# A change to a kernel

A Trainium2 kernel in Tile for eight cores. Each change is traced through the code before it is run; then its result is given, and at the end why.

## The reference

~~~python
import numpy as np
import jax
import jax.numpy as jnp
def _softmax(x, axis=-1):
    return jax.nn.softmax(x, axis=axis)
def _gelu(x):
    return jax.nn.gelu(x, approximate=True)
def _silu(x):
    return jax.nn.silu(x)
def _sigmoid(x):
    return jax.nn.sigmoid(x)
def _layernorm(x, axis=-1, eps=1e-05):
    m = jnp.mean(x, axis=axis, keepdims=True)
    v = jnp.var(x, axis=axis, keepdims=True)
    return (x - m) / jnp.sqrt(v + eps)
def _scatter_add(tgt, idx, src, axis=0):
    return tgt.at[idx].add(src)
def _segment_sum(src, seg, n):
    return jax.ops.segment_sum(src, seg, n)
kernel_name = 'mk_seq_postln_d1_jaxref_r8_d1ba2f'
def setup_float32(seed: int=0):
    np.random.seed(seed)
    _w = jnp.asarray
    def _L0_attn_setup():
        import jax, jax.numpy as jnp
        import numpy as np
        HIDDEN = 512
        NUM_HEADS = 32
        HEAD_DIM = HIDDEN // NUM_HEADS
        def _fp8_roundtrip(x):
            return x.astype(jnp.float8_e4m3fn).astype(jnp.float32)
        key = jax.random.key(0)
        ks = jax.random.split(key, 10)
        B, S = (2, 512)
        hidden_states = jax.random.normal(ks[0], (B, S, HIDDEN), dtype=jnp.float32)
        scale = 0.02
        def lin(kw, kb):
            w = jax.random.normal(kw, (HIDDEN, HIDDEN), dtype=jnp.float32) * scale
            b = jax.random.normal(kb, (HIDDEN,), dtype=jnp.float32) * scale
            return (w, b)
        wq, bq = lin(ks[1], ks[2])
        wk, bk = lin(ks[3], ks[4])
        wv, bv = lin(ks[5], ks[6])
        wl, bl = lin(ks[7], ks[8])
        wq, bq = (_fp8_roundtrip(wq), _fp8_roundtrip(bq))
        wk, bk = (_fp8_roundtrip(wk), _fp8_roundtrip(bk))
        wv, bv = (_fp8_roundtrip(wv), _fp8_roundtrip(bv))
        return {'hidden_states': hidden_states, 'wq': wq, 'bq': bq, 'wk': wk, 'bk': bk, 'wv': wv, 'bv': bv, 'wl': wl, 'bl': bl}
    _L0_attn_in = _L0_attn_setup()
    def _L0_ffn_setup():
        import jax, jax.numpy as jnp
        import numpy as np
        import math
        B, S, IN, OUT = (4, 256, 512, 512)
        E, R, K = (8, 64, 128)
        SCALE = 64.0 / 64.0
        MULTIPLIER = 1.0
        key = jax.random.key(0)
        ks = jax.random.split(key, 6)
        return {'x': jax.random.normal(ks[0], (B, S, IN), jnp.float32), 'W_org': jax.random.normal(ks[1], (OUT, IN), jnp.float32) * 0.02, 'lora_down': jax.random.normal(ks[2], (E, IN, R), jnp.float32) * 0.02, 'lora_up': jax.random.normal(ks[3], (E, R, OUT), jnp.float32) * 0.02, 'lora_keys': jax.random.normal(ks[4], (E, K), jnp.float32), 'Wq': jax.random.normal(ks[5], (K, IN), jnp.float32) * 0.02}
    _L0_ffn_in = _L0_ffn_setup()
    _d = {'L0_attn_hidden_states': _L0_attn_in['hidden_states'], 'L0_attn_wq': _L0_attn_in['wq'], 'L0_attn_bq': _L0_attn_in['bq'], 'L0_attn_wk': _L0_attn_in['wk'], 'L0_attn_bk': _L0_attn_in['bk'], 'L0_attn_wv': _L0_attn_in['wv'], 'L0_attn_bv': _L0_attn_in['bv'], 'L0_attn_wl': _L0_attn_in['wl'], 'L0_attn_bl': _L0_attn_in['bl'], 'L0_ffn_W_org': _L0_ffn_in['W_org'], 'L0_ffn_lora_down': _L0_ffn_in['lora_down'], 'L0_ffn_lora_up': _L0_ffn_in['lora_up'], 'L0_ffn_lora_keys': _L0_ffn_in['lora_keys'], 'L0_ffn_Wq': _L0_ffn_in['Wq']}
    _x0 = _d['L0_attn_hidden_states']
    _d['L0_attn_hidden_states'] = jax.random.normal(jax.random.fold_in(jax.random.key(0), 1), (4, 256, 512), dtype=_x0.dtype)
    del _x0
    return _d
def reference_float32(L0_attn_hidden_states, L0_attn_wq, L0_attn_bq, L0_attn_wk, L0_attn_bk, L0_attn_wv, L0_attn_bv, L0_attn_wl, L0_attn_bl, L0_ffn_W_org, L0_ffn_lora_down, L0_ffn_lora_up, L0_ffn_lora_keys, L0_ffn_Wq):
    def _L0_attn_ref(hidden_states, wq, bq, wk, bk, wv, bv, wl, bl):
        import jax, jax.numpy as jnp
        import numpy as np
        HIDDEN = 512
        NUM_HEADS = 32
        HEAD_DIM = HIDDEN // NUM_HEADS
        def _fp8_roundtrip(x):
            return x.astype(jnp.float8_e4m3fn).astype(jnp.float32)
        B, S, E = hidden_states.shape
        H, D = (NUM_HEADS, HEAD_DIM)
        q = (hidden_states @ wq.T + bq).reshape(B, S, H, D)
        k = (hidden_states @ wk.T + bk).reshape(B, S, H, D)
        v = (hidden_states @ wv.T + bv).reshape(B, S, H, D)
        latent = hidden_states @ wl.T + bl
        scores = jnp.einsum('bshd,bstd->bsht', q, k) / np.sqrt(D).astype(np.float32)
        probs = jax.nn.softmax(scores, axis=-1)
        context = jnp.einsum('bsht,bstd->bshd', probs, v).reshape(B, S, E)
        return context
    def _L0_ffn_ref(x, W_org, lora_down, lora_up, lora_keys, Wq):
        import jax, jax.numpy as jnp
        import numpy as np
        import math
        B, S, IN, OUT = (4, 256, 512, 512)
        E, R, K = (8, 64, 128)
        SCALE = 64.0 / 64.0
        MULTIPLIER = 1.0
        base = jnp.einsum('bsi,oi->bso', x, W_org)
        q = jnp.einsum('bi,ki->bk', x.mean(axis=1), Wq)
        scores = jnp.einsum('bk,ek->be', q, lora_keys) / math.sqrt(K)
        coeffs = jax.nn.softmax(scores, axis=-1)
        h = jnp.einsum('bsi,eir->bser', x, lora_down)
        delta = jnp.einsum('be,bser,ero->bso', coeffs, h, lora_up)
        return base + delta * (SCALE * MULTIPLIER)
    x = L0_attn_hidden_states
    x = _layernorm(x + _L0_attn_ref(x, L0_attn_wq, L0_attn_bq, L0_attn_wk, L0_attn_bk, L0_attn_wv, L0_attn_bv, L0_attn_wl, L0_attn_bl), axis=-1)
    x = _layernorm(x + _L0_ffn_ref(x, L0_ffn_W_org, L0_ffn_lora_down, L0_ffn_lora_up, L0_ffn_lora_keys, L0_ffn_Wq), axis=-1)
    return x
_drawn_inputs = setup_float32
def setup_float32(seed=0):
    import zlib
    import numpy as np
    out = dict(_drawn_inputs(seed))
    spreads = {}
    factors = {'L0_attn_wq': 3.133,
     'L0_attn_bq': 8.0,
     'L0_attn_wk': 2.825,
     'L0_attn_bk': 8.0,
     'L0_attn_bv': 8.0,
     'L0_ffn_lora_keys': 8.0,
     'L0_ffn_Wq': 8.0}
    for name, (base, spread) in spreads.items():
        noise = np.random.default_rng([zlib.crc32(name.encode()), seed]).standard_normal(out[name].shape)
        drawn = base * np.exp(spread * noise) if base else spread * noise
        out[name] = jnp.asarray(drawn.astype(out[name].dtype))
    for name, factor in factors.items():
        out[name] = (out[name] * factor).astype(out[name].dtype)
    return out
def setup_inputs():
    return {k: jnp.asarray(v).astype(jnp.bfloat16) for k, v in setup_float32(0).items()}
def reference(**inputs):
    out = reference_float32(**{k: v.astype(jnp.float32) for k, v in inputs.items()})
    return jax.tree.map(lambda v: v.astype(jnp.bfloat16), out)
~~~

## The kernel

This version passes the check below.

~~~python
from contextlib import ExitStack
from itertools import product
import concourse.bass as bass
import concourse.tile as tile
from concourse import mybir
from concourse.libnrt import get_dma_mask_from_physical, logical_to_physical_core_id
from concourse.masks import make_identity
BF = mybir.dt.bfloat16
F32 = mybir.dt.float32
ACT = mybir.ActivationFunctionType
ALU = mybir.AluOpType
AX = mybir.AxisListType
ET = mybir.EngineType
MESH = ("core_a", "core_b")
EPS = 1e-5
def input_shard_spec():
    return {"L0_attn_hidden_states": (MESH, "hbm", None)}
def _route(arm, rank):
    node = arm.logical - arm.logical % 8 + rank
    phys = logical_to_physical_core_id(node)
    return phys % 8, arm.pa.rid, get_dma_mask_from_physical(arm.pa.phys, phys)
def kernel(tc: tile.TileContext, ins: dict, outs: list) -> None:
    nc = tc.nc
    x_d = ins["L0_attn_hidden_states"][:].flatten_outer_dims()
    w_d = ins["L0_attn_wq"][:].rearrange("(p c) i -> p c i", c=4)
    wo_d = ins["L0_ffn_W_org"][:]
    down_d = ins["L0_ffn_lora_down"][:]
    up_d = ins["L0_ffn_lora_up"][:]
    keys_d = ins["L0_ffn_lora_keys"][:]
    fq_d = ins["L0_ffn_Wq"][:]
    out_d = outs[0][:].flatten_outer_dims()
    with tc.sbuf_pool(name="sb", bufs=1) as sb, tc.psum_pool(name="ps", bufs=1) as psp:
        keep = [psp.tile([128, 512], F32, name="bank%d" % b) for b in range(4)]
        early = tc.psum_pool(name="early", bufs=1)
        pool = early.__enter__()
        bank = [pool.tile([128, 512], F32, name="early%d" % b)[:] for b in range(4)]
        bank += [b[:] for b in keep]
        half = [b.bitcast(BF) for b in bank]
        recv = sb.tile([128, 8], F32, name="recv")
        gath = [sb.tile([128, 512], BF, name="gath%d" % r) for r in range(8)]
        mine = sb.tile([128, 512], BF, name="mine")
        coll = tc.collective(
            replica_groups=[list(range(8))],
            shared_outs=[recv[:]] + [g[:] for g in gath[1:]],
            sems=8,
        )
        order = tc.manual_schedule(engines={ET.PE, ET.Activation, ET.DVE, ET.SP, ET.Pool})
        with order, ExitStack() as stack:
            x = sb.tile([128, 512], BF, name="x")
            w0 = sb.tile([128, 4, 512], BF, name="w0")
            wt = {j: sb.tile([128, 4, 512], BF, name="wt%d" % j) for j in (1, 2)}
            wz = sb.tile([128, 512], BF, name="wz")
            nc.vector.memset(wz[:], 0.0)
            bias = [sb.tile([128, 512], BF, name="bias%d" % j) for j in range(3)]
            for j in range(3):
                nc.vector.memset(bias[j][:], 0.0)
            center = sb.tile([128, 128], BF, name="center")
            nc.vector.memset(center[:], -1.0 / 512.0)
            ident = sb.tile([128, 128], BF, name="ident")
            make_identity(nc, ident[:])
            nc.sync.dma_start(out=x[:], in_=x_d)
            for c in (slice(0, 1), slice(1, 2), slice(2, 4)):
                nc.sync.dma_start(out=w0[:, c], in_=w_d[:, c])
            nc.scalar.preload_act_table_set("natural_log_exp_and_others")
            for j, c in enumerate("qkv"):
                nc.gpsimd.dma_start(out=bias[j][0:1, :], in_=ins["L0_attn_b" + c][:].unsqueeze(0))
            fq = sb.tile([128, 512], BF, name="fq")
            keys = sb.tile([8, 128], BF, name="keys")
            wo = sb.tile([128, 4, 512], BF, name="wo")
            down = sb.tile([128, 8, 4, 64], BF, name="down")
            up = sb.tile([128, 4, 512], BF, name="up")
            for j, c in ((1, "k"), (2, "v")):
                nc.sync.dma_start_transpose(out=wt[j][:], in_=ins["L0_attn_w" + c][:])
            for c in range(4):
                nc.sync.dma_start(out=wo[:, c], in_=wo_d[c * 128 : c * 128 + 128])
            nc.sync.dma_start(out=fq[:], in_=fq_d)
            nc.sync.dma_start(out=keys[:], in_=keys_d)
            for e in (slice(0, 4), slice(4, 8)):
                nc.sync.dma_start(
                    out=down[:, e].rearrange("p e c r -> p e (c r)"),
                    in_=down_d[e].rearrange("e (p c) r -> p e (c r)", c=4),
                )
            for c in (slice(0, 2), slice(2, 4)):
                nc.sync.dma_start(
                    out=up[:, c],
                    in_=up_d.rearrange("e r o -> (e r) o").rearrange("(c p) o -> p c o", p=128)[:, c],
                )
            eps = sb.tile([128, 1], F32, name="eps")
            nc.vector.memset(eps[:], EPS)
            V = sb.tile([128, 32, 19], BF, name="V")
            nc.vector.memset(V[:, :, 16:17], 1.0)
            pmask = sb.tile([128, 2], F32, name="pmask")
            nc.vector.tensor_reduce(
                out=pmask[:],
                in_=ident[:].rearrange("p (a par d) -> p par a d", par=2, d=16),
                axis=AX.XY,
                op=ALU.add,
            )
            def vcopy(out, in_):
                nc.vector.tensor_copy(out=out, in_=in_)
            def acopy(out, in_):
                nc.scalar.copy(out=out, in_=in_)
            def busy(b, n, cols=512):
                for _ in range(n):
                    nc.tensor.matmul(
                        bank[b][:, 0:cols], lhsT=wz[:, 0:128], rhs=wz[:, 0:cols],
                        start=True, stop=True,
                    )
            PS = {(0, 0): 4, (0, 1): 5, (1, 0): 6, (1, 1): 7, (2, 0): 0, (2, 1): 1}
            TB = {(0, 0): 0, (0, 1): 2, (1, 0): 0, (1, 1): 2, (2, 0): 0, (2, 1): 2}
            ps = {
                key: bank[b][:, 0:256].rearrange("p (c n) -> p c n", c=2) for key, b in PS.items()
            }
            def bias_mm(j, hf, start):
                nc.tensor.matmul(
                    ps[j, hf],
                    lhsT=ident[:, 0:1].to_broadcast([128, 128]),
                    rhs=bias[j][:].rearrange("p (q c) -> p c q", c=4)[:, hf * 2 : hf * 2 + 2],
                    start=start,
                    stop=not start,
                )
            busy(7, 32, 64)
            xT = sb.tile([128, 4, 128], BF, name="xT")
            xTj = sb.tile([128, 4, 128], BF, name="xTj")
            hx = [half[b][:, 0:512].rearrange("p (c n) -> p c n", c=4) for b in range(8)]
            for ic in range(4):
                nc.tensor.transpose(
                    hx[4 + ic // 2][:, ic % 2, :], x[:, ic * 128 : (ic + 1) * 128], ident[:]
                )
            vcopy(xT[:, 0:2], hx[4][:, 0:2])
            acopy(xT[:, 2:4], hx[5][:, 0:2])
            for ic in range(4):
                nc.gpsimd.tensor_copy(
                    out=xTj[:, ic].rearrange("p (j tb r) -> p j tb r", j=4, tb=4),
                    in_=xT[:, ic].rearrange("p (tb j r) -> p j tb r", tb=4, j=4),
                )
            wT = {}
            def trans_w(j, hf):
                for g in range(8):
                        k, ic = (g // 4, g % 4) if hf == 0 else (g % 2, g // 2)
                        hb = half[TB[j, hf] + ic // 2].rearrange("p (i k m) -> p i k m", i=4, k=2)
                        nc.tensor.transpose(
                            hb[:, ic % 2, k, :],
                            w0[:, hf * 2 + k, ic * 128 : (ic + 1) * 128],
                            ident[:],
                        )
                wT[j, hf] = sb.tile([128, 4, 2, 128], BF, name="wT%d%d" % (j, hf))
            def evac_w(j, hf, part, eng=None):
                b = TB[j, hf] + part
                (eng or (vcopy, acopy)[part])(
                    wT[j, hf][:, part * 2 : part * 2 + 2].rearrange("p i k m -> p (i k m)"),
                    half[b][:, 0:512],
                )
            hd = [sb.tile([128, 32, 16], BF, name="hd%d" % j) for j in range(2)]
            def proj_mm(j, hf, first=False, last=True, ics=range(4)):
                for ic in ics:
                    nc.tensor.matmul(
                        ps[j, hf],
                        lhsT=(xTj if j == 2 else xT)[:, ic, :],
                        rhs=wT[j, hf][:, ic] if j == 0 else wt[j][:, ic].rearrange(
                            "p (q c) -> p c q", c=4
                        )[:, hf * 2 : hf * 2 + 2],
                        start=first and ic == 0,
                        stop=last and ic == 3,
                    )
            def proj_hd(j, hf):
                if j < 2:
                    out = hd[j][:, :, hf * 8 : hf * 8 + 8].rearrange("p t (c q) -> p c q t", c=2)
                else:
                    out = V[:, :, 0:16].rearrange("p t (q c) -> p c q t", c=4)
                    out = out[:, hf * 2 : hf * 2 + 2]
                high = half[PS[j, hf]][:, 1:512:2]
                nc.vector.transpose(
                    out=out, in_=high.rearrange("p (c h q) -> p c q h", c=2, q=4)
                )
            def dT(j, jj, b, k):
                nc.tensor.transpose(
                    hx[b][:, k, :],
                    hd[j][:, jj * 8 : jj * 8 + 8, :].rearrange("p t d -> p (t d)"),
                    ident[:],
                )
            trans_w(0, 0)
            evac_w(0, 0, 0)
            evac_w(0, 0, 1)
            busy(7, 1, 256)
            busy(7, 1, 64)
            trans_w(0, 1)
            evac_w(0, 1, 0, acopy)
            evac_w(0, 1, 1, vcopy)
            proj_mm(0, 0, first=True, last=False)
            bias_mm(0, 0, False)
            proj_hd(0, 0)
            proj_mm(0, 1, first=True, last=False)
            bias_mm(0, 1, False)
            proj_hd(0, 1)
            bias_mm(1, 0, True)
            proj_mm(1, 0)
            proj_hd(1, 0)
            bias_mm(1, 1, True)
            proj_mm(1, 1)
            proj_hd(1, 1)
            qs = sb.tile([128, 4, 4, 2, 32], BF, name="qs")
            hq = [hx[4 + g][:, 0:2].rearrange("p j (tb h) -> p j tb h", tb=4) for g in range(2)]
            for jj in range(4):
                dT(0, jj, 4 + jj // 2, jj % 2)
            for e in range(2):
                nc.vector.tensor_scalar(
                    out=qs[:, 0:2, :, e], in0=hq[0], scalar1=pmask[:, e : e + 1], scalar2=None,
                    op0=ALU.mult,
                )
                nc.scalar.activation(
                    qs[:, 2:4, :, e], hq[1], ACT.Copy, scale=pmask[:, e : e + 1]
                )
            ks = sb.tile([128, 4, 128], BF, name="ks")
            bias_mm(2, 0, True)
            for jj in range(4):
                dT(1, jj, 6 + jj // 2, jj % 2)
            vcopy(ks[:, 0:2], hx[6][:, 0:2])
            acopy(ks[:, 2:4], hx[7][:, 0:2])
            proj_mm(2, 0)
            proj_hd(2, 0)
            vh = V[:, :, 0:16].rearrange("p t (q g c) -> p g t q c", g=2, c=2)
            vs = sb.tile([128, 32, 4], F32, name="vs")
            nc.gpsimd.tensor_tensor(out=vs[:], in0=vh[:, 0, :, :, 0], in1=vh[:, 0, :, :, 1], op=ALU.add)
            nc.gpsimd.tensor_tensor(
                out=vs[:, :, 0:2], in0=vs[:, :, 0:2], in1=vs[:, :, 2:4], op=ALU.add
            )
            nc.gpsimd.tensor_tensor(
                out=V[:, :, 17:18], in0=vs[:, :, 0:1], in1=vs[:, :, 1:2], op=ALU.add
            )
            skip = sb.tile([128, 512], BF, name="skip")
            xsum = sb.tile([128, 1], F32, name="xsum")
            nc.scalar.activation(skip[:], x[:], ACT.Copy, accum_out=xsum[:])
            raws = sb.tile([128, 3, 33], BF, name="raws")
            rinv = sb.tile([128, 33], BF, name="rinv")
            nc.gpsimd.memset(raws[:, :, 32:33], 0.0)
            nc.gpsimd.memset(rinv[:, 32:33], 1.0)
            nc.gpsimd.tensor_copy(out=raws[:, 1, 32:33], in_=xsum[:])
            S = [bank[4 + rg] for rg in range(4)]
            for rg2, j, tb, rg1 in product(range(2), range(4), range(4), range(2)):
                rg = rg2 * 2 + rg1
                p, c = tb % 2 * 64, tb // 2 * 128 + j * 32
                nc.tensor.matmul(
                    S[rg][p : p + 64, c : c + 32],
                    lhsT=qs[rg * 32 : rg * 32 + 32, j, tb],
                    rhs=ks[rg * 32 : rg * 32 + 32, j, tb * 32 : tb * 32 + 32],
                    start=j == 0 and tb < 2,
                    stop=False,
                    skip_group_check=True,
                )
            nm = sb.tile([128, 4, 8], BF, name="nm")
            P = [sb.tile([128, 2, 128], BF, name="P%d" % rg) for rg in range(4)]
            PT = sb.tile([128, 4, 2, 128], BF, name="PT")
            def neg_max(rg):
                nc.vector.tensor_reduce(
                    out=nm[:, rg, :],
                    in_=S[rg][:, 0:256].rearrange("p (s t) -> p s t", t=32),
                    axis=AX.X,
                    op=ALU.max,
                    negate=True,
                )
            def sub_max(rg, act=True):
                nc.tensor.matmul(
                    S[rg][:, 0:256],
                    lhsT=ident[:],
                    rhs=nm[:, rg, :].unsqueeze(2).to_broadcast([128, 8, 32]),
                    start=False,
                    stop=True,
                    skip_group_check=True,
                )
                if act:
                    exp_p(rg)
            def exp_p(rg):
                nc.scalar.activation(
                    P[rg][:].rearrange("p b m -> p (b m)"), S[rg][:, 0:256], ACT.Exp, scale=0.25
                )
            def trans_p(rg):
                for e in range(2):
                    nc.tensor.transpose(hx[4 + rg][:, e, :], P[rg][:, e, :], ident[:])
            def context(rg):
                for e in range(2):
                    for tb in range(4):
                        for j in range(4):
                            a = rg * 2 + e
                            nc.tensor.matmul(
                                O[tb * 32 : tb * 32 + 32, j, a * 64 : a * 64 + 19],
                                lhsT=PT[j * 32 : j * 32 + 32, rg, tb // 2].rearrange(
                                    "p (g h) -> p g h", g=4
                                )[:, tb % 2 * 2 + e],
                                rhs=V[j * 32 : j * 32 + 32, tb * 8 + a, :],
                                start=True,
                                stop=True,
                            )
            bias_mm(2, 1, True)
            proj_mm(2, 1, ics=range(2))
            for rg in range(4):
                neg_max(rg)
                sub_max(rg)
                if rg < 2:
                    proj_mm(2, 1, ics=(rg + 2,))
            trans_p(0)
            trans_p(1)
            proj_hd(2, 1)
            with nc.allow_low_precision(reason="sums of eight bfloat16 values"):
                nc.vector.tensor_reduce(
                    out=V[:, :, 18:19], in_=vh[:, 1], axis=AX.XY, op=ALU.add
                )
            early.__exit__(None, None, None)
            mid = tc.psum_pool(name="mid", bufs=1)
            O = mid.__enter__().tile([128, 4, 512], F32, name="O")
            vcopy(PT[:, 0], hx[4][:, 0:2])
            trans_p(2)
            vcopy(PT[:, 1], hx[5][:, 0:2])
            acopy(PT[:, 2], hx[6][:, 0:2])
            trans_p(3)
            vcopy(PT[:, 3], hx[7][:, 0:2])
            for rg in range(4):
                context(rg)
            cc = stack.enter_context(coll)
            sem_x, sem_g = cc.sems[0], cc.sems
            kps = bank[5][:, 256:272]
            for k in range(4):
                nc.tensor.matmul(
                    kps[:, k * 4 : k * 4 + 4],
                    lhsT=keys[:],
                    rhs=ident[0:8, (k // 2 + k) % 2 : 8 : 2],
                    start=True,
                    stop=True,
                )
            keysT = sb.tile([128, 2, 2, 4], BF, name="keysT")
            nc.scalar.activation(
                keysT[:].rearrange("p k m c -> p (k m c)"), kps, ACT.Copy,
                scale=128.0**-0.5 / 256.0,
            )
            oh = [slice(0, 256), slice(256, 512)]
            Y = [keep[2 + hf][:, 0:256] for hf in range(2)]
            def trans_wo(c):
                b, col = WO[c]
                for oc in range(4):
                    nc.tensor.transpose(
                        half[b][:, col + oc * 128 : col + oc * 128 + 128], wo[:, oc, c::4], ident[:]
                    )
            def evac_wo(c, copy):
                b, col = WO[c]
                copy(woT[:, c], half[b][:, col : col + 512])
            WO = {0: (4, 0), 1: (4, 512), 2: (5, 0), 3: (0, 0)}
            for hf in range(2):
                nc.tensor.matmul(
                    Y[hf], lhsT=ident[:], rhs=x[:, oh[hf]], start=True, stop=False
                )
            woT = sb.tile([128, 4, 512], BF, name="woT")
            gps = keep[1][:, 320:384].rearrange("p (c e) -> p c e", c=4)
            gT = sb.tile([128, 4, 16], BF, name="gT")
            for c in range(4):
                nc.tensor.matmul(
                    gps[:, c, :],
                    lhsT=fq[:, c::4],
                    rhs=keysT[:].rearrange("p k m c -> p (k m c)"),
                    start=True,
                    stop=True,
                )
            acopy(gT[:], gps)
            trans_wo(0)
            trans_wo(1)
            evac_wo(0, acopy)
            evac_wo(1, acopy)
            high = O[:].rearrange("p j (a d) -> p (j a) d", d=64).bitcast(BF)[:, :, 1:38:2]
            raw = sb.tile([128, 16, 32], BF, name="raw")
            for ds in (slice(16, 19), slice(0, 8), slice(8, 16)):
                nc.vector.transpose(
                    out=raws[:, :, 0:32] if ds.start == 16 else raw[:, ds],
                    in_=high[:, :, ds].rearrange("p a d -> p d a"),
                )
                if ds.start == 0:
                    with nc.allow_low_precision(reason="the context is rounded to bfloat16"):
                        nc.vector.reciprocal(rinv[:, 0:32], raws[:, 0, 0:32])
            mid.__exit__(None, None, None)
            ctx = sb.tile([128, 32, 16], BF, name="ctx")
            late = tc.psum_pool(name="late", bufs=1)
            pool = late.__enter__()
            bank = [pool.tile([128, 512], F32, name="late%d" % b)[:] for b in range(4)]
            bank += [b[:] for b in keep]
            half = [b.bitcast(BF) for b in bank]
            hx = [h[:, 0:512].rearrange("p (c n) -> p c n", c=4) for h in half]
            gcp = keep[1][:, 400:464].rearrange("p (c e) -> p c e", c=4)
            gc = sb.tile([128, 4, 16], BF, name="gc")
            st = sb.tile([128, 2, 6], F32, name="sta")
            YT = [bank[2 + q][:, 0:256].rearrange("p (c n) -> p c n", c=2) for q in range(2)]
            nc.tensor.matmul(gcp, lhsT=ident[:], rhs=gT[:], start=True, stop=False)
            for c in range(4):
                nc.tensor.matmul(
                    gcp,
                    lhsT=center[:],
                    rhs=gT[:, c : c + 1, :].to_broadcast([128, 4, 16]),
                    start=False,
                    stop=c == 3,
                )
            def normalize(engine, ds, hf):
                hs = slice(hf * 16, hf * 16 + 16)
                engine.tensor_tensor(
                    out=ctx[:, hs, ds].rearrange("p h d -> p d h"),
                    in0=raw[:, ds, hs],
                    in1=rinv[:, hs].unsqueeze(1).to_broadcast([128, ds.stop - ds.start, 16]),
                    op=ALU.mult,
                )
            def y_mm(hf):
                nc.tensor.matmul(
                    Y[hf], lhsT=ident[:], rhs=ctx[:].rearrange("p h d -> p (h d)")[:, oh[hf]], start=False, stop=True
                )
            def yt_mm(c, res):
                src = x[:] if res else ctx[:].rearrange("p h d -> p (h d)")
                nc.tensor.matmul(
                    YT[c // 2][:, c % 2], lhsT=src[:, c::4], rhs=ident[:],
                    start=res and c % 2 == 0, stop=False, skip_group_check=True,
                )
            yt_mm(0, True)
            yt_mm(1, True)
            yt_mm(2, True)
            normalize(nc.gpsimd, slice(0, 4), 0)
            normalize(nc.vector, slice(4, 16), 0)
            y_mm(0)
            normalize(nc.gpsimd, slice(0, 4), 1)
            normalize(nc.vector, slice(4, 16), 1)
            yt_mm(3, True)
            y_mm(1)
            negm = sb.tile([128, 1], BF, name="negm")
            negj = sb.tile([128, 2, 33], F32, name="negj")
            with nc.allow_low_precision(reason="the mean enters a bfloat16 matmul"):
                nc.vector.tensor_tensor_reduce(
                    out=negj[:],
                    in0=raws[:, 1:3],
                    in1=rinv[:].unsqueeze(1).to_broadcast([128, 2, 33]),
                    scale=-1.0 / 512.0,
                    scalar=0.0,
                    op0=ALU.mult,
                    op1=ALU.add,
                    accum_out=negm[:],
                )
            ycT = sb.tile([128, 4, 128], BF, name="ycT")
            for q in range(2):
                yt_mm(q * 2, False)
                yt_mm(q * 2 + 1, False)
                nc.tensor.matmul(
                    YT[q],
                    lhsT=negm[:].to_broadcast([128, 128]),
                    rhs=ident[:].unsqueeze(1).to_broadcast([128, 2, 128]),
                    start=False,
                    stop=True,
                    skip_group_check=True,
                )
            acopy(gc[:], gcp)
            acopy(ycT[:, 0:2], YT[0])
            acopy(ycT[:, 2:4], YT[1])
            trans_wo(2)
            trans_wo(3)
            for hf in range(2):
                nc.vector.bn_stats(out=st[:, hf, :], in_=keep[2 + hf][:, 0:256])
            mv = sb.tile([128, 2], F32, name="mva")
            nc.vector.bn_aggr(out=mv[:], in_=st[:])
            lv = sb.tile([128, 2], F32, name="lv")
            r = sb.tile([128, 1], BF, name="r")
            nc.scalar.activation(lv[:, 0:1], mv[:, 1:2], ACT.Ln, bias=eps[:])
            nc.scalar.activation(r[:], lv[:, 0:1], ACT.Exp, scale=-0.5)
            yg = bank[0][:, 256:272]
            ygs = sb.tile([128, 16], BF, name="ygs")
            sc = bank[1][:, 256:272]
            part = sb.tile([128, 8], F32, name="part")
            h = sb.tile([128, 512], BF, name="h")
            def down_mm(hf, ics):
                for ic in ics:
                    nc.tensor.matmul(
                        bank[2 + hf][:, 0:256].rearrange("p (e r) -> p e r", e=4),
                        lhsT=ycT[:, ic, :],
                        rhs=down[:, hf * 4 : hf * 4 + 4, ic, :],
                        start=ic == 0,
                        stop=ic == 3,
                    )
                if ic == 3:
                    acopy(h[:, hf * 256 : hf * 256 + 256], bank[2 + hf][:, 0:256])
            for c in range(4):
                nc.tensor.matmul(yg, lhsT=ycT[:, c], rhs=gc[:, c], start=c == 0, stop=c == 3)
            vcopy(ygs[:], yg)
            down_mm(0, range(3))
            nc.tensor.matmul(
                sc, lhsT=r[:].to_broadcast([128, 128]), rhs=ygs[:], start=True, stop=True
            )
            down_mm(0, (3,))
            down_mm(1, range(4))
            evac_wo(2, vcopy)
            vcopy(part[0:64, :], sc[0:64, 0:8])
            acopy(part[64:128, :], sc[64:128, 8:16])
            eps2 = sb.tile([128, 1], F32, name="eps2")
            nc.vector.tensor_scalar(
                out=eps2[:], in0=mv[:, 1:2], scalar1=EPS, scalar2=EPS, op0=ALU.add, op1=ALU.mult
            )
            evac_wo(3, vcopy)
            n_x = None
            for arm in tc.SwitchCoreId([ET.Pool], n=128):
                pid, rid, mask = _route(arm, (arm.logical % 8) ^ 1)
                mask &= -mask
                n_x = bin(mask).count("1")
                cc.remote_dma(
                    recv[:], part[:], remote_sem=sem_x, pid=pid, routing_id=rid, dma_engine_mask=mask
                )
            cc.wait_inc(sem_x, n_x, acquire=[recv[:]])
            tot = sb.tile([128, 8], F32, name="tot")
            gm = sb.tile([128, 1], F32, name="gm")
            nc.vector.tensor_tensor_reduce(
                out=tot[:], in0=part[:], in1=recv[:], scale=-1.0, scalar=3.0e38,
                op0=ALU.add, op1=ALU.min, accum_out=gm[:],
            )
            ge = sb.tile([128, 8], F32, name="ge")
            gs = sb.tile([128, 1], F32, name="gs")
            nc.scalar.activation(ge[:], tot[:], ACT.Exp, bias=gm[:], scale=-1.0, accum_out=gs[:])
            hb = [hx[b][:, 0, :] for b in (4, 5, 0, 1)]
            def base_mm(ic, hf):
                nc.tensor.matmul(
                    Y[hf],
                    lhsT=ycT[:, ic, :],
                    rhs=woT[:, ic, oh[hf]],
                    start=False,
                    stop=False,
                    skip_group_check=True,
                )
            def trans_h(c):
                nc.tensor.transpose(hb[c], h[:, c * 128 : c * 128 + 128], ident[:])
            base_mm(0, 0)
            base_mm(0, 1)
            trans_h(0)
            trans_h(1)
            base_mm(1, 0)
            base_mm(1, 1)
            trans_h(2)
            trans_h(3)
            base_mm(2, 0)
            base_mm(3, 0)
            base_mm(2, 1)
            base_mm(3, 1)
            cf = sb.tile([128, 4], F32, name="cf")
            nc.vector.reciprocal(gs[:], gs[:])
            nc.scalar.activation(cf[:], ge[:, 0:4], ACT.Copy, scale=gs[:])
            hT = [sb.tile([128, 128], BF, name="hT%d" % c) for c in range(4)]
            for c in (0, 2):
                nc.vector.tensor_scalar(
                    out=hT[c][:],
                    in0=hb[c],
                    scalar1=ge[:, c : c + 1],
                    scalar2=gs[:],
                    op0=ALU.mult,
                    op1=ALU.mult,
                )
                nc.scalar.activation(
                    hT[c + 1][:], hb[c + 1], ACT.Copy, scale=cf[:, c + 1 : c + 2]
                )
            st2 = sb.tile([128, 2, 6], F32, name="stb")
            def up_mm(c, hf):
                nc.tensor.matmul(
                    Y[hf],
                    lhsT=hT[c][:],
                    rhs=up[:, c, oh[hf]],
                    start=False,
                    stop=c == 3,
                    skip_group_check=True,
                )
            for c, hf in ((0, 0), (0, 1), (1, 0), (2, 0), (3, 0), (1, 1), (2, 1), (3, 1)):
                up_mm(c, hf)
            ubf = sb.tile([128, 512], BF, name="ubf")
            for hf in range(2):
                nc.vector.bn_stats(out=st2[:, hf, :], in_=keep[2 + hf][:, 0:256])
            acopy(ubf[:, oh[0]], Y[0])
            mv2 = sb.tile([128, 2], F32, name="mvb")
            nc.vector.bn_aggr(out=mv2[:], in_=st2[:])
            r2 = sb.tile([128, 1], F32, name="r2")
            vcopy(ubf[:, oh[1]], Y[1])
            nc.scalar.activation(lv[:, 1:2], mv2[:, 1:2], ACT.Ln, bias=eps2[:])
            nc.scalar.activation(r2[:], lv[:, 1:2], ACT.Exp, scale=-0.5)
            nc.vector.tensor_scalar(
                out=mine[:],
                in0=ubf[:],
                scalar1=mv2[:, 0:1],
                scalar2=r2[:],
                op0=ALU.subtract,
                op1=ALU.mult,
            )
            for arm in tc.SwitchCoreId([ET.Pool, ET.SP, ET.Activation], n=128):
                rk = arm.logical % 8
                if rk:
                    if rk % 2 == 0:
                        nc.gpsimd.tensor_copy(out=mine[0:1, 0:1], in_=mine[0:1, 0:1])
                    pid, rid, mask = _route(arm, 0)
                    cc.remote_dma(
                        gath[rk][:], mine[:], remote_sem=sem_g[rk], pid=pid, routing_id=rid,
                        dma_engine_mask=mask,
                    )
                else:
                    nc.sync.dma_start(out=out_d[0:128, :], in_=mine[:])
                    for k, s in enumerate((1, 3, 5, 4, 7, 2, 6)):
                        src = logical_to_physical_core_id(arm.logical + s)
                        n = bin(get_dma_mask_from_physical(src, arm.pa.phys)).count("1")
                        cc.wait_inc(sem_g[s], n, acquire=[gath[s][:]])
                        q = nc.scalar if k in (1, 3) else nc.sync
                        q.dma_start(out=out_d[s * 128 : (s + 1) * 128, :], in_=gath[s][:])
            late.__exit__(None, None, None)
~~~

## The check

Each version is built for the chip and then run in the instruction-level simulator with its race detector on. The run must end, and the outputs must be finite and agree with the reference within bounds. A version can fail by a data race, a semaphore race, a deadlock, NaN or inf, wrong values, a read of memory that it has not written, or a refusal by the build. The simulator fills memory that was never written with NaN and refuses most reads of bytes that still belong to an earlier tile. Tile gives a tile its slot at its first write; tiles of one tag take their slots in the order in which the code first writes them, while other ready work may be reordered; a deadlock over slots is found when the kernel is built. The race detector takes semaphore waits and drains, with what follows from them, as order. Queue order serves between TensorE's matmuls and transposes, except in the row-tile case below; on another engine it does not order a compute instruction's write after an earlier compute instruction's read, whatever the distance. It also counts as data races, when nothing orders them, two engines on one PSUM bank and 32-partition quadrant, reads included; two matmuls from different row tiles of one tiling mode into one bank and quadrant; and two Pool instructions in which different Q7 cores both read or both write the same 16 partitions, the cores being counted from each operand's start partition. A wait on an engine's compute instruction covers its earlier compute instructions. Most reads of SBUF or PSUM bytes last written under another tensor's name are refused, padding included.

## Change 1, to the kernel above

~~~diff
--- before.py
+++ after.py
@@ -37,11 +37,12 @@
         bank += [b[:] for b in keep]
         half = [b.bitcast(BF) for b in bank]
         recv = sb.tile([128, 8], F32, name="recv")
-        gath = [sb.tile([128, 512], BF, name="gath%d" % r) for r in range(8)]
-        mine = sb.tile([128, 512], BF, name="mine")
+        raw_half = [sb.tile([128, 256], BF, name="rawhalf%d" % r) for r in range(8)]
+        gath = [sb.tile([128, 516], BF, name="gath%d" % r) for r in range(8)]
+        mine = gath[0]
         coll = tc.collective(
             replica_groups=[list(range(8))],
-            shared_outs=[recv[:]] + [g[:] for g in gath[1:]],
+            shared_outs=[recv[:]] + [g[:] for g in gath[1:] + raw_half[1:]],
             sems=8,
         )
         order = tc.manual_schedule(engines={ET.PE, ET.Activation, ET.DVE, ET.SP, ET.Pool})
@@ -484,11 +485,11 @@
             nc.tensor.matmul(
                 sc, lhsT=r[:].to_broadcast([128, 128]), rhs=ygs[:], start=True, stop=True
             )
+            evac_wo(2, vcopy)
+            vcopy(part[0:64, :], sc[0:64, 0:8])
+            vcopy(part[64:128, :], sc[64:128, 8:16])
             down_mm(0, (3,))
             down_mm(1, range(4))
-            evac_wo(2, vcopy)
-            vcopy(part[0:64, :], sc[0:64, 0:8])
-            acopy(part[64:128, :], sc[64:128, 8:16])
             eps2 = sb.tile([128, 1], F32, name="eps2")
             nc.vector.tensor_scalar(
                 out=eps2[:], in0=mv[:, 1:2], scalar1=EPS, scalar2=EPS, op0=ALU.add, op1=ALU.mult
@@ -564,40 +565,45 @@
                 )
             for c, hf in ((0, 0), (0, 1), (1, 0), (2, 0), (3, 0), (1, 1), (2, 1), (3, 1)):
                 up_mm(c, hf)
-            ubf = sb.tile([128, 512], BF, name="ubf")
+            ubf = sb.tile([128, 256], BF, name="ubf")
             for hf in range(2):
                 nc.vector.bn_stats(out=st2[:, hf, :], in_=keep[2 + hf][:, 0:256])
-            acopy(ubf[:, oh[0]], Y[0])
+            acopy(raw_half[0][:], Y[0])
+            def send(dst, src, rk, arm):
+                pid, rid, mask = _route(arm, 0)
+                cc.remote_dma(
+                    dst, src, remote_sem=sem_g[rk], pid=pid, routing_id=rid, dma_engine_mask=mask
+                )
+            for arm in tc.SwitchCoreId([ET.Pool], n=128):
+                rk = arm.logical % 8
+                if rk:
+                    send(raw_half[rk][:], raw_half[0][:], rk, arm)
             mv2 = sb.tile([128, 2], F32, name="mvb")
             nc.vector.bn_aggr(out=mv2[:], in_=st2[:])
-            r2 = sb.tile([128, 1], F32, name="r2")
-            vcopy(ubf[:, oh[1]], Y[1])
+            stat = [g[:, 512:516].bitcast(F32) for g in gath]
+            vcopy(ubf[:], Y[1])
+            vcopy(stat[0][:, 0:1], mv2[:, 0:1])
             nc.scalar.activation(lv[:, 1:2], mv2[:, 1:2], ACT.Ln, bias=eps2[:])
-            nc.scalar.activation(r2[:], lv[:, 1:2], ACT.Exp, scale=-0.5)
-            nc.vector.tensor_scalar(
-                out=mine[:],
-                in0=ubf[:],
-                scalar1=mv2[:, 0:1],
-                scalar2=r2[:],
-                op0=ALU.subtract,
-                op1=ALU.mult,
-            )
-            for arm in tc.SwitchCoreId([ET.Pool, ET.SP, ET.Activation], n=128):
+            nc.scalar.activation(stat[0][:, 1:2], lv[:, 1:2], ACT.Exp, scale=-0.5)
+            def scale_half(rk, out, in_):
+                nc.vector.tensor_scalar(
+                    out=out, in0=in_, scalar1=stat[rk][:, 0:1], scalar2=stat[rk][:, 1:2],
+                    op0=ALU.subtract, op1=ALU.mult,
+                )
+            scale_half(0, mine[:, oh[1]], ubf[:])
+            for arm in tc.SwitchCoreId([ET.Pool, ET.SP, ET.Activation, ET.DVE], n=128):
                 rk = arm.logical % 8
                 if rk:
                     if rk % 2 == 0:
-                        nc.gpsimd.tensor_copy(out=mine[0:1, 0:1], in_=mine[0:1, 0:1])
-                    pid, rid, mask = _route(arm, 0)
-                    cc.remote_dma(
-                        gath[rk][:], mine[:], remote_sem=sem_g[rk], pid=pid, routing_id=rid,
-                        dma_engine_mask=mask,
-                    )
+                        nc.gpsimd.tensor_copy(out=mine[0:1, 256:257], in_=mine[0:1, 256:257])
+                    send(gath[rk][:, 256:516].bitcast(F32), mine[:, 256:516].bitcast(F32), rk, arm)
                 else:
-                    nc.sync.dma_start(out=out_d[0:128, :], in_=mine[:])
-                    for k, s in enumerate((1, 3, 5, 4, 7, 2, 6)):
-                        src = logical_to_physical_core_id(arm.logical + s)
-                        n = bin(get_dma_mask_from_physical(src, arm.pa.phys)).count("1")
-                        cc.wait_inc(sem_g[s], n, acquire=[gath[s][:]])
-                        q = nc.scalar if k in (1, 3) else nc.sync
-                        q.dma_start(out=out_d[s * 128 : (s + 1) * 128, :], in_=gath[s][:])
+                    for k, s in enumerate((0, 1, 3, 5, 4, 7, 2, 6)):
+                        if s:
+                            src = logical_to_physical_core_id(arm.logical + s)
+                            n = bin(get_dma_mask_from_physical(src, arm.pa.phys)).count("1")
+                            cc.wait_inc(sem_g[s], 2 * n, acquire=[gath[s][:], raw_half[s][:]])
+                        scale_half(s, gath[s][:, oh[0]], raw_half[s][:])
+                        q = nc.scalar if k in (2, 4) else nc.sync
+                        q.dma_start(out=out_d[s * 128 : (s + 1) * 128, :], in_=gath[s][:, 0:512])
             late.__exit__(None, None, None)
~~~

### Trace

1. The hunks in order.
 - Buffers: eight `raw_half` tiles [128,256] bf16 are added. `gath` widens from 512 to 516 columns. `mine` becomes `gath[0]`. `shared_outs` gains `raw_half[1:]`.
 - Router part: `evac_wo(2, vcopy)` and the two `part` copies move ahead of `down_mm(0, (3,))`. The second `part` copy goes from ACT to DVE.
 - Tail: `ubf` shrinks to 256 columns. `acopy` of `Y[0]` goes to `raw_half[0]`. A Pool-only switch sends it on `sem_g[rk]`.
 - Statistics: mean and rstd land in `gath[0][:, 512:516]` viewed as F32, and `r2` goes.
 - Final switch: DVE is added. Senders ship columns 256:516. Rank 0 waits for `2 * n`, scales the first half and stores columns 0:512.

2. Space. Added: 8·512 + 8·8 = 4160 bytes per partition. Removed: `mine` 1024, half of `ubf` 512, `r2` 4. The growth is about 2.6 KB. The large tiles (`w0` 4 KB, `wt` 8 KB, `wo`, `woT`, `down`, `up` 4 KB each, `gath` 8 KB, and the rest of 2 KB or less) stay far below the roughly 208 KiB that the Trainium skill's SBUF page gives as usable. Closed.

3. Names. The old list also held `gath[0]`, which nothing used, so `mine = gath[0]` collides with no earlier content. `gath[0]` is outside `shared_outs`, and no core sends to it: `send(gath[rk]...)` runs only under `if rk`. No remote write hits a core's own `mine`. The same holds for `raw_half[0]`. `r2` has no use left after the hunk, and `ubf` is read only by `scale_half(0, mine[:, oh[1]], ubf[:])`, with shape [128,256] on both sides.

4. Views. `g[:, 512:516].bitcast(F32)`: four bf16 give two F32 at byte 1024, a multiple of 4; the row is 1032 bytes, 258 F32. `gath[rk][:, 256:516].bitcast(F32)` starts at byte 512 and spans 520 bytes, 130 F32, equal on source and destination. Both sides have the same dtype, so the DMA casts nothing. The scalars are [128,1] F32 each, so the pair shares a dtype as the skill's DVE operand page asks.

5. Moved evacuation. PE order now is `yg`, `down_mm(0, range(3))`, `sc`, then the last `down_mm` pieces. `sc` is in bank 1, `down_mm(0)` in bank 2, `down_mm(1)` in bank 3. `evac_wo(2)` reads bank 5 (`keep[1]`), filled by `trans_wo(2)` earlier in the code. Could the DVE reads meet a PE write in bank 1? The next PE write there is `trans_h(3)` through `hx[1]`, later in the code, and it is tracked against the reads of `sc`. Bank 5 is next written by `trans_h(1)`, also later. Every dependence points backward in program order, so the move makes no cycle.

6. `part`. Rows 0–63 and rows 64–127 are both written by DVE now, from one PSUM input each. The readers are the `recv` exchange and the DVE reduce after it; both come later and both rows are covered. On ACT only a copy is removed, and no wait of another instruction went only with it: consumers of `part` depend on DVE instead. Closed.

7. First send. `acopy(raw_half[0][:], Y[0])` writes all 256 columns. Then, for example on rank 3: `send(raw_half[3][:], raw_half[0][:], 3, arm)` on Pool. The source is ACT-written, and the tracked dependence makes Pool wait for ACT. Is `raw_half[0]` overwritten while the DMA reads? No later line writes it; rank 0 alone reads it again. `Y[0]` is also read by `bn_stats` on DVE in the same bank: two engines on one PSUM bank is the collision the skill warns of, but `nc.vector.bn_stats` precedes `acopy` in code and they fall under the tracked same-bank pairing. The same goes for `vcopy(ubf[:], Y[1])`, which stays on DVE with the second `bn_stats`.

8. Rank 0 in this switch emits nothing, since `if rk:` is false. An empty arm leaves no semaphore count behind in its own instructions. Whether the builder treats an empty arm specially is not printed, and it is not taken as a fault.

9. Second send. Order on DVE: `bn_aggr`, `vcopy(ubf)`, `vcopy(stat[0][:, 0:1], mv2[:, 0:1])`; ACT: Ln, then Exp into `stat[0][:, 1:2]`; DVE: `scale_half(0, mine[:, oh[1]], ubf[:])`, which reads both statistics. The two statistic writes are at bytes 1024–1027 and 1028–1031, disjoint. The send covers bytes 512–1031, that is columns 256:512 from `scale_half` and 512:516 from the statistics. All are written. Columns 0:256 are unwritten on senders and are not sent. The Pool poke moved to `mine[0:1, 256:257]`, a written element; at 0:1 it would have read unwritten bytes. Pool's poke and the DMA are both after DVE by data dependence.

10. Semaphore counts. A sender issues two remote DMAs on `sem_g[rk]` with the mask of `_route(arm, 0)`, from `get_dma_mask_from_physical(arm.pa.phys, phys)`. Rank 0 computes `n` from `get_dma_mask_from_physical(src, arm.pa.phys)`: sender and receiver in the same argument order, hence the same mask and the same popcount. Each DMA raises the semaphore by `n`, 2n in total. Can the wait be met by one DMA plus part of the other? The skill warns that two DMAs in flight on one semaphore fill each other's count. Here one DMA gives at most n and there is no third increment, so 2n is reached only with both complete. No earlier wait on `sem_g[s]` with value n exists; the only wait is `2 * n`. `sem_x` is `cc.sems[0]` and takes the `recv` exchange; `rk` runs 1..7 for `sem_g`, so index 0 is not shared. Closed.

11. Rank 0's loop. k=0, s=0: no wait; `scale_half(0, gath[0][:, 0:256], raw_half[0][:])` reads the ACT copy and the local statistics, then SP stores 0:512, whose second half came from step 9. k=1, s=1: wait 2n, acquire `gath[1]` and `raw_half[1]`, then DVE reads `raw_half[1]` (512 bytes arrived) and `stat[1]` (bytes 1024–1031 arrived with the second DMA), and writes columns 0:256, which no remote write touches. k=4, s=4: the same, stored by ACT. k=7, s=6: the same, SP. Each s occurs once and the rows 0..1023 are covered.

12. Does DVE obey the wait? The acquire names both tiles that DVE reads. The earlier use `cc.wait_inc(sem_x, n_x, acquire=[recv[:]])` is followed by a DVE read of `recv`, so an acquire orders DVE consumers. DVE is in the switch's engine list, as its instructions in the arm require. The acquire also names columns 0:256, which no remote write touches, but their first reader is the store, after DVE's write.

13. Values. The first half of each row is bf16(`Y[0]`), minus the F32 mean, times the F32 rstd, cast to bf16: the same arithmetic as before, with statistics carried as raw F32 bits. `stat[s]` pairs with the same sender's `raw_half[s]`. No mix-up of ranks appears.

14. Remote writes before the receiver is ready? `stack.enter_context(coll)` is well before, and its shared list includes `raw_half[1:]`. Nothing on rank 0 uses those tiles before its waits, so an early arrival overwrites no live data.

15. No fault is established. The riskiest access is DVE's read of `raw_half[s]` and `stat[s]` after two unordered DMAs on one semaphore; `cc.wait_inc(sem_g[s], 2 * n, acquire=[gath[s][:], raw_half[s][:]])` closes it. What remains uncertain is the unseen handling of shared semaphores and of the empty arm. The forecast is a pass.

Verdict before the run: it passes the check (chance of passing: 83 in 100).

### Result

The version passed the check.

## Why change 1 passed

A near version produced NaN or inf:

~~~text
concourse.bass_interp.WorkerFailure: Worker process crashed during simulation: 3 (exit code 1), 5 (exit code 1)
Worker 3 raised bass_rust.NonfiniteError: gath0_120 has 1 nonfinite elements, 0.0030048076923076925%
(The other workers' errors are in this exception's `raised`, and on stderr.)
~~~

From that version to this one:

~~~diff
--- before.py
+++ after.py
@@ -597,5 +597,5 @@
                     if rk % 2 == 0:
                         nc.gpsimd.tensor_copy(out=mine[0:1, 256:257], in_=mine[0:1, 256:257])
-                    send(gath[rk][:, 256:516], mine[:, 256:516], rk, arm)
+                    send(gath[rk][:, 256:516].bitcast(F32), mine[:, 256:516].bitcast(F32), rk, arm)
                 else:
                     for k, s in enumerate((0, 1, 3, 5, 4, 7, 2, 6)):
~~~

The place where this could most easily have broken is the second send. It carries two kinds of bytes in one DMA: bf16 results in columns 256:512 and two F32 statistics per partition in columns 512:516.

`send(gath[rk][:, 256:516].bitcast(F32), mine[:, 256:516].bitcast(F32), rk, arm)` moves them as F32. The near version sent the same bytes as bf16. Each F32 statistic then counts as two bf16 elements, and its low half, arbitrary mantissa bits, can have an all-ones exponent, which is inf or NaN.

The message fits. 260 columns by 128 partitions are 33280 elements, and one of them is 0.0030048 %, the printed figure. The tile is `gath0`, the send's source. The message gives no index, but the version that passed sends the same bytes and its outputs are finite. So no result in columns 256:512 is inf or NaN and each statistic is finite as F32, its upper half included; the bad element is a low half. The percentage fits 33280 elements and the poke reads one, so the even ranks' poke is not involved.

The rule comes from the message, whose percentage counts bf16 elements, and from the repair, which changes only the view: the simulator tests a moved operand for finiteness in its access dtype. Under F32 each statistic is one finite number. Two bf16 results sharing a word could be non-finite only if the upper one had an all-ones exponent, so finite results stay finite.

The bytes moved are the same in both versions. A chip would likely copy them alike (not run).

The trace in hindsight. The forecast was right, but the deciding line was closed for a lesser reason. Step 4 checked the view's sizes and noted "the DMA casts nothing". That is true, yet it is equally true of the failing bf16 send, so it does not explain why `.bitcast(F32)` is needed. Step 15 put the main risk on the shared semaphore instead.

Recounted: growth of 4160 less 1540 is 2620 bytes, and 520 bytes are 130 F32.

Step 8, the empty arm, rested on builder behaviour that is not printed, and step 12, the acquire on DVE, on the precedent of `recv`. The pass settles both for the simulator; `cc.wait_inc` holds accesses to acquired buffers, which includes DVE's reads here. The count of `2 * n` also held.

To carry over. When a change packs F32 values into a bf16 tile and sends them in the same DMA, check the dtype of the view at each transfer: the simulator tests finiteness in that dtype, and the low half of a finite F32 can read as a bf16 NaN or inf.
